# A change to a kernel

A Trainium2 kernel in raw Bass. Each change is traced through the code before it is run; then its result is given, and at the end why.

## The inputs

From the reference program:

~~~python
kernel_name = 'mk_gnn_preln_d2_gnn_r8_b52c8a'
~~~

The reference program's inputs, by name, type and shape:

~~~text
x: float32 [6250, 128]
src: int32 [106250]
dst: int32 [106250]
edge_attr_128: float32 [106250, 128]
edge_weight: float32 [106250]
L0_gnn_W_msg: float32 [384, 128]
L0_gnn_W_self: float32 [128, 128]
L1_gnn_W1_l: float32 [128, 128]
L1_gnn_b1_l: float32 [128]
L1_gnn_W1_r: float32 [128, 128]
L1_gnn_W2_l: float32 [128, 128]
L1_gnn_b2_l: float32 [128]
L1_gnn_W2_r: float32 [128, 128]
~~~

## The kernel

This version passes the check below. Parts that the changes do not touch are left out, as marked.

~~~python
from contextlib import ExitStack
import numpy as np
import concourse.bass as bass
from concourse import mybir
# ... lines 5 to 11 stand in the diff
E = 106250
D = 128
NB = 49
NP = NB * 128
NT = 831
EP = NT * 128
NV = 277
PADN = 6252
FAR = 30000
NWC = 13
# ... lines 22 to 27 stand in the diff
def node_span(e0, e1):
    lo = 0
    while lo < N and 17 * (lo + 1) + spread(lo + 1) <= e0:
        lo += 1
    hi = lo
    while hi < NP and 17 * hi - spread(hi) <= e1:
        hi += 1
    return lo, hi
def cover_blocks():
    out = []
    for g in range(NG):
        lo, hi = node_span(1536 * g, min(1536 * g + 1535, EP - 1))
        hi = min(hi, PADN + 1)
        out.append((lo // 128, min((hi + 127) // 128, NB)))
    out[-1] = (out[-1][0], NB)
    return out
def cand_start(w):
    return int(min(max((68 * w - 1030) // 128, 0), NT - NCAND))
CI, CIO, CI32, CP, CP32, CDUM, CTHR, CT0, CLB, CUB, CC1, CC2 = np.cumsum(
    [0, 128, 128, 32, 1, 1, 1, NWC, NWC, 1, 1, NWC]).tolist()
NCON = CC2 + NWC
KA, KB, KF, KL, KG, KH, KC = np.cumsum([0, 832, 831, 3, 3, 1, 1]).tolist()
NIDX = 2 * NT + NV + NG
NCHK = KC + NWC * NCAND
def constants():
# ... lines 53 to 56 left out
    c[:, CI32:CI32 + 32] = np.arange(32)
    c[:, CP] = p
    c[:, CP32] = p % 32
    c[:, CDUM] = NP + p
    cov = cover_blocks()
    c[:, CLB] = 0
    c[:, CUB] = NP
    for g, (a, b) in enumerate(cov):
        c[g, CLB] = 128 * a
        c[g, CUB] = 128 * b - 1
    for k in range(NWC):
        w = 128 * k + p
        t0 = np.array([cand_start(v) for v in w])
        c[:, CTHR + k] = 4 * w
# ... lines 71 to 74 left out
def layout(x, src, dst, ea, ew, wm, ws, w1l, b1, w1r, w2l, b2, w2r):
# ... lines 76 to 81 left out
    def fold(a):
        return np.ascontiguousarray(a.reshape(NV, 128, 3).transpose(1, 0, 2).reshape(128, NT))
    p = np.arange(128)
    chk = np.zeros((128, NCHK), np.int32)
    chk[:, KA:KA + 832] = dstf[(NT * p)[:, None] + np.arange(832)[None]]
    chk[:, KB:KB + 831] = dstf[(NT * p)[:, None] + 128 + np.arange(831)[None]]
    v = np.minimum(3 * p[:, None] + np.arange(3)[None], NV - 1)
    chk[:, KF:KF + 3] = dstp[384 * v]
    chk[:, KL:KL + 3] = dstp[384 * v + 383]
    g = np.minimum(p, NG - 1)
    chk[:, KG] = dstp[1536 * g]
    chk[:, KH] = dstp[np.minimum(1536 * g + 1535, EP - 1)]
    for k in range(NWC):
# ... lines 95 to 97 left out
    idx = np.zeros((128, NIDX), np.int32)
    idx[:, 0:NT] = fold(srcp)
    idx[:, NT:2 * NT] = fold(dstp)
    idx[:, 2 * NT:2 * NT + NV] = b3[None]
    b3p = np.concatenate([b3, b3[-1:].repeat(4 * NG - NV)])
    idx[:, 2 * NT + NV:2 * NT + NV + NG] = b3p.reshape(NG, 4).T[p // 32]
    return {
        "x": np.concatenate([x, np.zeros((NP - N, D), np.float32)]),
        "ea": np.concatenate([ea, np.zeros((pad, D), np.float32)]),
        "idx": idx,
        "ew": fold(ewp),
        "chk": chk,
        "con": constants(),
        "dsr": dstp.reshape(NT, 128),
        "rec": np.ascontiguousarray(np.stack([srcf, dstf], 1).reshape(-1, 1)),
        "eww": ewp.reshape(EP, 1),
        "wts": np.concatenate([ws, wm[0:D], wm[D:2 * D], wm[2 * D:], w1l.T, w1r.T, w2l.T, w2r.T], 1),
        "bia": np.ascontiguousarray(np.broadcast_to(np.concatenate([b1, b2])[None], (128, 2 * D))),
    }
def build(nc, A, out):
    ctx = ExitStack()
    def sb(name, shape, dt, where=ctx):
        return where.enter_context(nc.sbuf_tensor(name, shape, dt))
    def sem(name):
        return ctx.enter_context(nc.semaphore(name))
    def dram(name, shape, dt):
# ... lines 124 to 129 stand in the diff
    s2_d = dram("s2_d", (NP + 128, 128), F32)
    g1_d = dram("g1_d", (NP, D), F32)
    g2_d = dram("g2_d", (NP, D), F32)
    with ctx:
        ps = [ctx.enter_context(nc.psum_tensor(f"ps{i}", [128, 512], F32)) for i in range(8)]
        H = sb("H", [128, NB, D], F32)
        con = sb("con", [128, NCON], F32)
        idx = sb("idx", [128, NIDX], I32)
        ew = sb("ew", [128, NT], F32)
        W = sb("W", [128, 8, D], F32)
        bia = sb("bia", [128, 2, D], F32)
        flag = sb("flag", [1, 4], I32)
        ones = sb("ones", [128, 128], F32)
        st = sb("st", [128, 2, 7, 6], F32)
        mv = sb("mv", [128, 2, 7, 2], F32)
        ve = sb("ve", [128, 2, 7], F32)
        sd = sb("sd", [128, 2, 7], F32)
        rs = sb("rs", [128, 2, 7], F32)
        nm = sb("nm", [128, 2, 7], F32)
# ... lines 149 to 170 stand in the diff
        sdf = sb("sdf", [128, 1], F32, slo)
        sR = sb("sR", [128, 258], F32, slo)
        sdg = sb("sdg", [128, 128], F32, slo)
        sel = sb("sel", [128, 128], F32, slo)
        stp = sb("stp", [128, 128], F32, slo)
        sfm = sb("sfm", [128, 4], F32, slo)
        sid = sb("sid", [128, 1], I32, slo)
        sO = sb("sO", [128, 258], F32, slo)
        sT = sb("sT", [128, 384], F32, slo)
        sh = sb("sh", [128, 128], F32, slo)
        sx = sb("sx", [128, 128], F32, slo)
        sy = sb("sy", [128, 128], F32, slo)
        sst = sb("sst", [128, 6], F32, slo)
        smv = sb("smv", [128, 2], F32, slo)
        sv = sb("sv", [128, 8], F32, slo)
        slo.close()
# ... lines 187 to 193 stand in the diff
        s_wf = sem("s_wf")
        s_v = sem("s_v")
        s_vp = sem("s_vp")
        s_flag = sem("s_flag")
        s_ve = sem("s_ve")
        s_sq = sem("s_sq")
        s_rs = sem("s_rs")
        s_ln = sem("s_ln")
        s_hst = sem("s_hst")
        s_dc = sem("s_dc")
        s_pd = {g: sem(f"s_pd{g}") for g in (2, 4, 6)}
        s_go = {k: sem("s_go_" + k) for k in ("sp", "act", "dve", "pe", "pool")}
        chain = [0]
        def link(e, ins):
            chain[0] += 1
            ins.then_inc(s_dc, 1)
            e.wait_ge(s_dc, chain[0])
        def blocks(t):
            return t.rearrange("(b p) f -> p b f", p=128)
        hb = blocks(h_d)
        xb = blocks(A["x"])
        rec2 = A["rec"].rearrange("(e two) o -> e (two o)", two=2)
        def common_sp(e):
# ... lines 217 to 223 stand in the diff
            e.dma_start(bia[:, :, :], A["bia"].rearrange("p (k f) -> p k f", f=D)).then_inc(s_lw, 16)
            for c in range(7):
                e.wait_ge(s_ln, c + 1)
                e.dma_start(hb[:, 7 * c:7 * c + 7, :], H[:, 7 * c:7 * c + 7, :]).then_inc(s_hst, 16)
        def common_dve(e):
            e.memset(ones[:, :], 1.0).then_inc(s_dc, 1)
            chain[0] += 1
            e.wait_ge(s_ld, 32)
            thr = con[:, CTHR:CTHR + NWC]
            cand = chk[:, KC:KC + NWC * NCAND].rearrange("p (k c) -> p k c", c=NCAND)
            link(e, e.tensor_tensor(cnd[:, :, :], cand, thr.unsqueeze(2).broadcast_to([128, NWC, NCAND]), ALU.is_lt))
            link(e, e.tensor_reduce(cnt[:, :], cnd[:, :, :], AX.X, ALU.add))
            link(e, e.scalar_tensor_tensor(c1f[:, :], cnt[:, :], -1.0, con[:, CT0:CT0 + NWC], ALU.add, ALU.add))
            link(e, e.tensor_scalar(c1f[:, :], c1f[:, :], 0.0, None, ALU.max))
            e.tensor_copy(c1i[:, :], c1f[:, :]).then_inc(s_c1, 1)
            e.tensor_tensor(wv[:, 0:13], cnt[:, :], con[:, CC1:CC1 + NWC], ALU.is_lt)
            e.tensor_tensor(wv[:, 13:26], cnt[:, :], con[:, CC2:CC2 + NWC], ALU.is_gt)
            e.scalar_tensor_tensor(wv[:, 26:29], chk[:, KL:KL + 3], -31.0, chk[:, KF:KF + 3], ALU.add, ALU.is_gt)
            e.tensor_tensor(wv[:, 29:30], chk[:, KG:KG + 1], con[:, CLB:CLB + 1], ALU.is_lt)
            e.tensor_tensor(wv[:, 30:31], chk[:, KH:KH + 1], con[:, CUB:CUB + 1], ALU.is_gt)
            link(e, e.tensor_tensor(ck1[:, 0:831], chk[:, KA:KA + 831], chk[:, KA + 1:KA + 832], ALU.is_gt))
            e.tensor_reduce(wv[:, 31:32], ck1[:, 0:831], AX.X, ALU.add)
            e.tensor_scalar(ck2[:, 0:831], chk[:, KA:KA + 831], 2, None, ALU.arith_shift_right)
            link(e, e.tensor_scalar(ck3[:, 0:831], chk[:, KB:KB + 831], 2, None, ALU.arith_shift_right))
            link(e, e.tensor_tensor(ck1[:, 0:831], ck2[:, 0:831], ck3[:, 0:831], ALU.is_equal))
            link(e, e.tensor_reduce(wv[:, 32:33], ck1[:, 0:831], AX.X, ALU.add))
# ... lines 250 to 256 stand in the diff
                for b in range(7):
                    last = e.bn_aggr(mv[:, i, b, :], st[:, i, b, :])
                link(e, last)
                e.tensor_scalar(ve[:, i, :], mv[:, i, :, 1], EPS, None, ALU.add).then_inc(s_ve, 1)
            def scale(c):
                i = c % 2
                e.wait_ge(s_sq, c + 1)
                link(e, e.reciprocal(rs[:, i, :], sd[:, i, :]))
                link(e, e.tensor_tensor(tm[:, i, :], rs[:, i, :], rs[:, i, :], ALU.mult))
                link(e, e.tensor_tensor(tm[:, i, :], tm[:, i, :], ve[:, i, :], ALU.mult))
                link(e, e.tensor_scalar(tm[:, i, :], tm[:, i, :], -0.5, 1.5, ALU.mult, ALU.add))
                if c >= 2:
                    e.wait_ge(s_ln, c - 1)
                link(e, e.tensor_tensor(rs[:, i, :], rs[:, i, :], tm[:, i, :], ALU.mult))
                e.scalar_tensor_tensor(nm[:, i, :], mv[:, i, :, 0], -1.0, rs[:, i, :], ALU.mult, ALU.mult)\
                    .then_inc(s_rs, 1)
            stats(0)
            for c in range(7):
                if c + 1 < 7:
                    stats(c + 1)
                if c == 1:
                    e.wait_ge(s_vp, 1)
                    e.tensor_copy(flag[0:1, 0:1], ps[7][0:1, 0:1]).then_inc(s_flag, 1)
                scale(c)
                if c == 3:
                    e.wait_ge(s_rf, 16 * NWC)
                    link(e, e.tensor_tensor(rcm[:, :, :], rows[:, :, :],
                                            thr.unsqueeze(2).broadcast_to([128, NWC, 128]), ALU.is_lt))
                    link(e, e.tensor_reduce(cnt[:, :], rcm[:, :, :], AX.X, ALU.add))
                    link(e, e.scalar_tensor_tensor(c1f[:, :], c1f[:, :], 128.0, cnt[:, :], ALU.mult, ALU.add))
                    e.tensor_scalar(pos[:, :], c1f[:, :], 2.0, None, ALU.mult).then_inc(s_pos, 1)
        def common_act(e):
            def root(c):
                e.wait_ge(s_ve, c + 1)
                e.activation(sd[:, c % 2, :], ve[:, c % 2, :], ACT.Sqrt).then_inc(s_sq, 1)
            def apply(c):
                e.wait_ge(s_rs, c + 1)
                for b in range(7):
                    last = e.activation(H[:, 7 * c + b, :], H[:, 7 * c + b, :], ACT.Relu,
                                        bias=nm[:, c % 2, b:b + 1], scale=rs[:, c % 2, b:b + 1])
                last.then_inc(s_ln, 1)
# ... lines 298 to 302 left out
        def common_pe(e):
            e.wait_ge(s_v, 1)
            e.matmul(ps[7][0:1, 0:1], vt[:, 0:1], ones[:, 0:1], start=True, stop=True).then_inc(s_vp, 1)
        def common_pool(e):
# ... lines 307 to 311 left out
            for k in range(NWC):
                e.indirect_dma_start(win[:, k, :], None, A["rec"], bass.IndirectOffsetOnAxis(pos[:, k:k + 1], 0))\
                    .then_inc(s_wf, 16)
        def choose(e, general, direct):
            e.wait_ge(s_flag, 1)
            bad = e.value_load(flag[0:1, 0:1], min_val=0, max_val=1 << 24)
            with e.If(bad > 0):
                general(e)
            with e.Else():
                direct(e)
        def turns():
# ... lines 323 to 365 left out
            def mm(o, n, lhs, rhs, start, stop):
                return ("pe", lambda e, b: e.matmul(ps[3][:, o:o + n], lhs, rhs, start=start, stop=stop,
                                                    skip_group_check=True))
# ... lines 369 to 408 left out
            last = sage(s2_d, g2_d, 6) + [
# ... lines 410 to 432 left out
        def general(me):
            def run(e):
                if me in ("sp", "pool"):
                    e.wait_ge(s_hst, 16 * 7)
                if me == "pool":
                    e.wait_ge(s_wf, 16 * NWC)
                if me == "pe":
                    e.wait_ge(s_lw, 32)
                if me == "dve":
                    e.wait_ge(s_wf, 16 * NWC)
                    e.wait_ge(s_ln, 7)
                    e.wait_ge(s_lw, 32)
                groups = turns()
                def body(g, n, steps, i):
                    for s, (who, f) in enumerate(steps):
                        if who == me:
                            if g + s:
                                e.wait_ge(s_go[me], 16)
                                e.sem_clear(s_go[me])
                            ins = f(e, i)
                            if who == "pool":
                                ins.then_inc(s_pd[g], 16)
                                own = sum(w == "pool" for w, _ in steps)
                                nth = sum(w == "pool" for w, _ in steps[:s + 1])
                                e.wait_ge(s_pd[g], i * (16 * own) + 16 * nth)
                                e.sem_inc(s_go[steps[(s + 1) % len(steps)][0]], 16)
                            elif s + 1 < len(steps):
                                ins.then_inc(s_go[steps[s + 1][0]], 16)
                            elif n == 1:
                                ins.then_inc(s_go[groups[g + 1][1][0][0] if g + 1 < len(groups) else "sp"], 16)
                            else:
                                ins.then_inc(s_go[steps[0][0]], 16)
                for g, (n, steps) in enumerate(groups):
                    if any(who == me for who, _ in steps):
                        if n == 1:
                            body(g, n, steps, 0)
                        else:
                            with e.Fori(0, n) as i:
                                body(g, n, steps, i)
                    if n > 1 and steps[0][0] == me and groups[g + 1][1][0][0] != me:
                        e.wait_ge(s_go[me], 16)
                        e.sem_clear(s_go[me])
                        e.sem_inc(s_go[groups[g + 1][1][0][0]], 16)
# ... lines 476 to 505 stand in the diff
    import concourse.bacc as bacc
    from concourse.bass_utils import run_bass_kernel_spmd
    arrays = {"in_" + k: np.ascontiguousarray(v) for k, v in layout(*[np.asarray(inputs[k]) for k in NAMES]).items()}
    nc = bacc.Bacc("TRN2", target_bir_lowering=False, num_devices=1)
    A = {k[3:]: nc.dram_tensor(k, v.shape, mybir.dt.from_np(v.dtype), kind="ExternalInput").ap()
         for k, v in arrays.items()}
    out = nc.dram_tensor("out", (N, D), F32, kind="ExternalOutput").ap()
    build(nc, A, out)
    r = run_bass_kernel_spmd(nc, [arrays], core_ids=[0])
    return r.results[0]["out"]
~~~

## The check

Each version is built for the chip and then run in the instruction-level simulator with its race detector on. The run must end, and the outputs must be finite and agree with the reference within bounds. A version can fail by a data race, a semaphore race, a deadlock, NaN or inf, wrong values, a read of memory that it has not written, or a refusal by the build. The simulator fills memory that was never written with NaN and refuses most reads of bytes that still belong to an earlier tile. The race detector takes semaphore waits and drains, with what follows from them, as order. Queue order serves between TensorE's matmuls and transposes, except in the row-tile case below; on another engine it does not order a compute instruction's write after an earlier compute instruction's read, whatever the distance. It also counts as data races, when nothing orders them, two engines on one PSUM bank and 32-partition quadrant, reads included; two matmuls from different row tiles of one tiling mode into one bank and quadrant; and two Pool instructions in which different Q7 cores both read or both write the same 16 partitions, the cores being counted from each operand's start partition. A wait on an engine's compute instruction covers its earlier compute instructions. Most reads of SBUF or PSUM bytes last written under another tensor's name are refused, padding included.

## Change 1, to the kernel above

~~~diff
--- before.py
+++ after.py
@@ -5,7 +5,9 @@
 from concourse.alu_op_type import AluOpType as ALU
 F32 = mybir.dt.float32
 I32 = mybir.dt.int32
+F32R = mybir.dt.float32r
 BF16 = mybir.dt.bfloat16
+U8 = mybir.dt.uint8
 ACT = mybir.ActivationFunctionType
 AX = mybir.AxisListType
 N = 6250
@@ -22,6 +24,14 @@
 NCAND = 18
 NG = 70
 EPS = 1e-5
+ND = 3
+NPR = 8
+NCOV = 6
+NU = 4
+NK = 3
+QG = 7
+NPAIR = 784
+NCH = 25
 def spread(n):
     f = min(max(n / N, 0.0), 1.0)
     return 6.0 * (2 * 50000 * f * (1 - f)) ** 0.5 + 60
@@ -124,6 +134,7 @@
         return nc.dram_tensor(name, shape, dt, kind="Internal").ap()
     h_d = dram("h_d", (NP, D), F32)
     x1_d = dram("x1_d", (NP, D), F32)
+    c_d = dram("c_d", (NCH, 128, NB, 256), U8)
     cnt_d = dram("cnt_d", (NWC * 512, 1), F32)
     s0_d = dram("s0_d", (NP + 128, 258), F32)
     s1_d = dram("s1_d", (NP + 128, 128), F32)
@@ -149,22 +160,65 @@
         tm = sb("tm", [128, 2, 7], F32)
         ident = con[:, CI:CI + 128]
         iota = con[:, CIO:CIO + 128]
+        cnt = sb("cnt", [128, NWC], F32)
+        c1f = sb("c1f", [128, NWC], F32)
+        c1i = sb("c1i", [128, NWC], I32)
+        wv = sb("wv", [128, 64], F32)
+        vt = sb("vt", [128, 1], F32)
+        pos = sb("pos", [128, NWC], I32)
+        invc = sb("invc", [128, NB], F32)
+        drel = sb("drel", [128, NT], F32)
+        l0 = ExitStack()
+        Dt = sb("Dt", [128, ND, 12, 257], F32, l0)
+        Sw = sb("Sw", [128, ND, 12, 32], F32, l0)
+        Pt = sb("Pt", [128, NPR, 257], F32, l0)
+        AB = sb("AB", [128, 2, 257], F32, l0)
+        Tb = sb("Tb", [128, 2, 384], F32, l0)
+        OH = sb("OH", [128, 2, NCOV, 128], F32, l0)
+        xt = sb("xt", [128, 3, 128], F32, l0)
+        x1 = sb("x1", [128, 3, 128], F32, l0)
+        tt = sb("tt", [128, 2, 128], F32, l0)
+        rowid = sb("rowid", [128, NG], F32, l0)
+        keyT = sb("keyT", [128, NWC * 128], F32, l0)
+        remT = sb("remT", [128, NWC * 128], F32, l0)
+        i196 = sb("i196", [128, 196], BF16, l0)
+        i128 = sb("i128", [128, 128], BF16, l0)
+        Jt = sb("Jt", [128, 8, 196], BF16, l0)
+        Rt = sb("Rt", [128, 8, 128], BF16, l0)
+        cn49 = sb("cn49", [NB, 128], F32, l0)
+        cnq = sb("cnq", [128, NWC, 4], F32, l0)
+        late = ExitStack()
+        Cb = sb("Cb", [128, 2, NB, 256], U8, late)
+        late.close()
+        early = ExitStack()
+        rows = sb("rows", [128, NWC, 128], I32, early)
+        rcm = sb("rcm", [128, NWC, 128], F32, early)
+        win = sb("win", [128, NWC, 256], I32, early)
+        wdl = sb("wdl", [128, NWC, 128], F32, early)
+        wky = sb("wky", [128, NWC, 128], F32, early)
+        early.close()
+        l0.close()
         pre = ExitStack()
         chk = sb("chk", [128, NCHK], I32, pre)
         ck1 = sb("ck1", [128, 832], F32, pre)
         ck2 = sb("ck2", [128, 832], I32, pre)
         ck3 = sb("ck3", [128, 832], I32, pre)
         cnd = sb("cnd", [128, NWC, NCAND], F32, pre)
-        cnt = sb("cnt", [128, NWC], F32, pre)
-        c1f = sb("c1f", [128, NWC], F32, pre)
-        c1i = sb("c1i", [128, NWC], I32, pre)
-        wv = sb("wv", [128, 64], F32, pre)
-        vt = sb("vt", [128, 1], F32, pre)
-        rows = sb("rows", [128, NWC, 128], I32, pre)
-        rcm = sb("rcm", [128, NWC, 128], F32, pre)
-        pos = sb("pos", [128, NWC], I32, pre)
-        win = sb("win", [128, NWC, 256], I32, pre)
         pre.close()
+        l1 = ExitStack()
+        hi = sb("hi", [128, NB, D], F32R, l1)
+        lo = sb("lo", [128, NB, D], F32R, l1)
+        Ut = sb("Ut", [128, NU, QG, 512], U8, l1)
+        Kt = sb("Kt", [128, NK, QG, 512], F32R, l1)
+        aT = sb("aT", [128, 2, 512], F32, l1)
+        hT = sb("hT", [128, 2, 128], F32, l1)
+        ut = sb("ut", [128, 2, 128], F32, l1)
+        xe = sb("xe", [128, 2, 128], F32, l1)
+        x2 = sb("x2", [128, 3, 128], F32, l1)
+        mxs = sb("mxs", [128, NB], F32, l1)
+        sms = sb("sms", [128, NB], F32, l1)
+        lns = sb("lns", [128, NB], F32, l1)
+        l1.close()
         slo = ExitStack()
         sdt = sb("sdt", [128, 2], I32, slo)
         swt = sb("swt", [128, 1], F32, slo)
@@ -187,7 +241,7 @@
         s_ld = sem("s_ld")
         s_li = sem("s_li")
         s_lw = sem("s_lw")
-        s_x = [sem(f"s_x{i}") for i in range(7)]
+        s_xc = [sem(f"s_xc{i}") for i in range(7)]
         s_c1 = sem("s_c1")
         s_rf = sem("s_rf")
         s_pos = sem("s_pos")
@@ -217,7 +271,7 @@
             e.dma_start(con[:, :], A["con"]).then_inc(s_ld, 16)
             e.dma_start(chk[:, :], A["chk"]).then_inc(s_ld, 16)
             for c in range(7):
-                e.dma_start(H[:, 7 * c:7 * c + 7, :], xb[:, 7 * c:7 * c + 7, :]).then_inc(s_x[c], 16)
+                e.dma_start(H[:, 7 * c:7 * c + 7, :], xb[:, 7 * c:7 * c + 7, :]).then_inc(s_xc[c], 16)
             e.dma_start(idx[:, :], A["idx"]).then_inc(s_li, 16)
             e.dma_start(ew[:, :], A["ew"]).then_inc(s_li, 16)
             e.dma_start(W[:, :, :], A["wts"].rearrange("p (k f) -> p k f", f=D)).then_inc(s_lw, 16)
@@ -250,7 +304,7 @@
             e.tensor_reduce(vt[:, :], wv[:, 0:33], AX.X, ALU.add).then_inc(s_v, 1)
             def stats(c):
                 i = c % 2
-                e.wait_ge(s_x[c], 16)
+                e.wait_ge(s_xc[c], 16)
                 for b in range(7):
                     last = e.bn_stats(st[:, i, b, :], H[:, 7 * c + b, :])
                 link(e, last)
@@ -476,30 +530,574 @@
                 if me == "sp":
                     e.wait_ge(s_go[me], 16)
             return run
-        plain = {}
-        for k in ("sp", "act", "pe", "dve", "pool"):
-            plain[k] = general(k)
+        tasks = []
+        def task(**parts):
+            tasks.append(parts)
+        cover = cover_blocks()
+        first = [min(g for g in range(NG) if cover[g][0] <= b < cover[g][1]) for b in range(NB)]
+        final = [max(g for g in range(NG) if cover[g][0] <= b < cover[g][1]) for b in range(NB)]
+        assert max(final[b] - first[b] + 1 for b in range(NB)) <= NCOV
+        thr = con[:, CTHR:CTHR + NWC]
+        s_ga = [sem(f"s_ga{i}") for i in range(ND)]
+        s_ea = [sem(f"s_ea{i}") for i in range(ND)]
+        s_xt = [sem(f"s_xt{i}") for i in range(3)]
+        s_xs = [sem(f"s_xs{i}") for i in range(3)]
+        s_cs = [sem(f"s_cs{i}") for i in range(2)]
+        s_one, s_sw, s_p1, s_pe, s_oh, s_p2, s_ab, s_tr, s_tb, s_li0, s_rd, s_x1, s_q2, s_r2, s_h1 = [
+            sem(n) for n in ("s_one", "s_sw", "s_p1", "s_pe", "s_oh", "s_p2", "s_ab", "s_tr", "s_tb", "s_li0", "s_rd",
+                             "s_x1", "s_q2", "s_r2", "s_h1")]
+        s_tab, s_tt, s_te, s_cn, s_cr, s_jr, s_cm, s_ce = [
+            sem(n) for n in ("s_tab", "s_tt", "s_te", "s_cn", "s_cr", "s_jr", "s_cm", "s_ce")]
+        def group_tiles(g):
+            return min(12, NT - 12 * g)
+        def whole(used, unit, n):
+            return unit * (used // n + 1)
+        def tables(e):
+            T = [128, NWC, 128]
+            e.wait_ge(s_li, 32)
+            base = idx[:, 2 * NT:2 * NT + NV]
+            e.tensor_tensor(drel[:, :].rearrange("p (v j) -> p v j", j=3),
+                            idx[:, NT:2 * NT].rearrange("p (v j) -> p v j", j=3),
+                            base.unsqueeze(2).broadcast_to([128, NV, 3]), ALU.subtract)
+            e.tensor_scalar(rowid[:, :], idx[:, 2 * NT + NV:2 * NT + NV + NG], con[:, CP32:CP32 + 1], None, ALU.add)
+            e.tensor_copy(i128[:, :], iota)
+            e.tensor_copy(i196[:, 0:128], iota)
+            e.tensor_scalar(i196[:, 128:196], iota[:, 0:68], 128.0, None, ALU.add)
+            link(e, e.memset(Dt[:, :, :, 256:257], 1.0))
+            e.sem_inc(s_one, 1)
+        def tables2(e):
+            T = [128, NWC, 128]
+            e.wait_ge(s_wf, 16 * NWC)
+            w = win[:, :, :].rearrange("p k (s two) -> p k s two", two=2)
+            link(e, e.tensor_tensor(wdl[:, :, :], w[:, :, :, 1], thr.unsqueeze(2).broadcast_to(T), ALU.subtract))
+            for j in range(4):
+                link(e, e.tensor_scalar(wky[:, :, :], wdl[:, :, :], float(j), None, ALU.is_equal))
+                link(e, e.tensor_reduce(cnq[:, :, j], wky[:, :, :], AX.X, ALU.add))
+            e.sem_inc(s_cn, 1)
+            link(e, e.tensor_scalar(wky[:, :, :], wdl[:, :, :], 3.0, 512.0, ALU.is_gt, ALU.mult))
+            link(e, e.tensor_tensor(wdl[:, :, :], wdl[:, :, :], wky[:, :, :], ALU.add))
+            link(e, e.tensor_scalar(rows[:, :, :], w[:, :, :, 0], 7, 2, ALU.arith_shift_right,
+                                    ALU.logical_shift_left))
+            link(e, e.tensor_tensor(wdl[:, :, :], wdl[:, :, :], rows[:, :, :], ALU.add))
+            link(e, e.tensor_scalar(rows[:, :, :], w[:, :, :, 0], 127, None, ALU.bitwise_and))
+            link(e, e.tensor_copy(wky[:, :, :], rows[:, :, :]))
+            e.sem_inc(s_tab, 1)
+        def cnt_out(e):
+            e.wait_ge(s_cn, 1)
+            e.dma_start(cnt_d.rearrange("(k p j) o -> p k (j o)", p=128, j=4), cnq[:, :, :]).then_inc(s_cr, 16)
+            e.wait_ge(s_cr, 16)
+            e.dma_start(cn49[:, :], cnt_d[0:NP, :].rearrange("(b p) o -> b (p o)", p=128)).then_inc(s_cr, 16)
+        def cnt_flip(e):
+            e.wait_ge(s_cr, 32)
+            e.wait_ge(s_te, 8)
+            e.transpose(ps[7][:, 0:NB], cn49[:, :], ident[0:NB, 0:NB]).then_inc(s_tt, 1)
+        def cnt_inv(e):
+            e.wait_ge(s_tt, 9)
+            link(e, e.tensor_scalar(invc[:, :], ps[7][:, 0:NB], 1.0, None, ALU.max))
+            link(e, e.reciprocal(invc[:, :], invc[:, :]))
+        task(dve=tables)
+        task(dve=tables2, sp=cnt_out)
+        def flip_tables(i):
+            src, dst = ((wdl, keyT), (wky, remT))[i % 2]
+            k0 = 4 * (i // 2)
+            n = min(4, NWC - k0)
+            def pe(e):
+                if i == 0:
+                    e.wait_ge(s_tab, 1)
+                if i >= 1:
+                    e.wait_ge(s_te, i)
+                for k in range(n):
+                    last = e.transpose(ps[7][:, 128 * k:128 * k + 128], src[:, k0 + k, :], ident)
+                last.then_inc(s_tt, 1)
+            def act(e):
+                e.wait_ge(s_tt, i + 1)
+                e.activation(dst[:, 128 * k0:128 * (k0 + n)], ps[7][:, 0:128 * n], ACT.Copy).then_inc(s_te, 1)
+            task(pe=pe, act=act)
+        def load_group(g):
+            s = g % ND
+            def sp(e):
+                if g >= ND:
+                    e.wait_ge(s_p1, g - ND + 1)
+                n = group_tiles(g)
+                for v in range(n // 3):
+                    e0 = 1536 * g + 384 * v
+                    e.dma_start(Dt[:, s, 3 * v:3 * v + 3, 128:256],
+                                A["ea"][e0:e0 + 384, :].rearrange("(p j) f -> p j f", j=3)).then_inc(s_ea[s], 16)
+            def pool(e):
+                if g == 0:
+                    e.wait_ge(s_hst, 16 * 7)
+                    e.wait_ge(s_li, 32)
+                if g >= ND:
+                    e.wait_ge(s_p1, g - ND + 1)
+                for t in range(group_tiles(g)):
+                    c = 12 * g + t
+                    e.indirect_dma_start(Dt[:, s, t, 0:128], None, h_d, bass.IndirectOffsetOnAxis(idx[:, c:c + 1], 0))\
+                        .then_inc(s_ga[s], 16)
+            def dve(e):
+                if g >= ND:
+                    e.wait_ge(s_p1, g - ND + 1)
+                for t in range(group_tiles(g)):
+                    c = 12 * g + t
+                    last = e.tensor_scalar(Sw[:, s, t, :], con[:, CI32:CI32 + 32], drel[:, c:c + 1], ew[:, c:c + 1],
+                                           ALU.is_equal, ALU.mult)
+                last.then_inc(s_sw, 1)
+            task(sp=sp, pool=pool, dve=dve)
+        def level1(g):
+            s = g % ND
+            nw = group_tiles(g) // 3
+            def pe(e):
+                if g == 0:
+                    e.wait_ge(s_one, 1)
+                e.wait_ge(s_ga[s], 192 * (g // ND) + 16 * group_tiles(g))
+                e.wait_ge(s_ea[s], 64 * (g // ND) + 16 * nw)
+                e.wait_ge(s_sw, g + 1)
+                if g >= 2:
+                    e.wait_ge(s_pe, g - 1)
+                for j in range(3):
+                    for i in range(nw):
+                        t = 3 * i + j
+                        last = e.matmul(ps[g % 2][32 * i:32 * i + 32, 0:257], Sw[:, s, t, :], Dt[:, s, t, :],
+                                        start=(j == 0), stop=(j == 2), skip_group_check=True)
+                last.then_inc(s_p1, 1)
+            def act(e):
+                e.wait_ge(s_p1, g + 1)
+                if g >= NPR:
+                    gone = sum(first[b] <= g - NPR for b in range(NB))
+                    assert all(final[b] < g for b in range(gone))
+                    e.wait_ge(s_p2, gone)
+                e.activation(Pt[0:32 * nw, g % NPR, :], ps[g % 2][0:32 * nw, 0:257], ACT.Copy).then_inc(s_pe, 1)
+            task(pe=pe, act=act)
+        def block_sum(b):
+            gs = range(first[b], final[b] + 1)
+            def rows_in(g):
+                return 32 * (group_tiles(g) // 3)
+            def dve(e):
+                if b >= 2:
+                    e.wait_ge(s_p2, b - 1)
+                for i, g in enumerate(gs):
+                    n = rows_in(g)
+                    last = e.tensor_scalar(OH[0:n, b % 2, i, :], iota[0:n, :], 128.0 * b, rowid[0:n, g:g + 1],
+                                           ALU.add, ALU.is_equal)
+                last.then_inc(s_oh, 1)
+            def pe(e):
+                e.wait_ge(s_oh, b + 1)
+                e.wait_ge(s_pe, final[b] + 1)
+                if b >= 1:
+                    e.wait_ge(s_ab, b)
+                for i, g in enumerate(gs):
+                    n = rows_in(g)
+                    last = e.matmul(ps[2][:, 0:257], OH[0:n, b % 2, i, :], Pt[0:n, g % NPR, :],
+                                    start=(i == 0), stop=(i == len(gs) - 1))
+                last.then_inc(s_p2, 1)
+            def act(e):
+                e.wait_ge(s_p2, b + 1)
+                if b >= 2:
+                    e.wait_ge(s_tr, b - 1)
+                    e.wait_ge(s_rd, b - 1)
+                e.activation(AB[:, b % 2, :], ps[2][:, 0:257], ACT.Copy).then_inc(s_ab, 1)
+            def sp(e):
+                if b >= 3:
+                    e.wait_ge(s_rd, b - 2)
+                e.dma_start(xt[:, b % 3, :], A["x"][128 * b:128 * b + 128, :]).then_inc(s_xt[b % 3], 16)
+            task(dve=dve, pe=pe, act=act, sp=sp)
+        def block_flip(b):
+            def pe(e):
+                if b == 0:
+                    e.wait_ge(s_ln, 7)
+                e.wait_ge(s_ab, b + 1)
+                if b >= 1:
+                    e.wait_ge(s_tb, b)
+                for o, t in enumerate((AB[:, b % 2, 0:128], AB[:, b % 2, 128:256], H[:, b, :])):
+                    last = e.transpose(ps[3][:, 128 * o:128 * o + 128], t, ident)
+                last.then_inc(s_tr, 1)
+            def act(e):
+                e.wait_ge(s_tr, b + 1)
+                if b >= 2:
+                    e.wait_ge(s_li0, b - 1)
+                e.activation(Tb[:, b % 2, :], ps[3][:, 0:384], ACT.Copy).then_inc(s_tb, 1)
+            task(pe=pe, act=act)
+        def block_mix(b):
+            def pe(e):
+                if b == 0:
+                    e.wait_ge(s_lw, 32)
+                e.wait_ge(s_tb, b + 1)
+                if b >= 1:
+                    e.wait_ge(s_rd, b)
+                T = Tb[:, b % 2, :]
+                e.matmul(ps[4][:, 0:256], T[:, 256:384], W[:, 0:2, :].rearrange("p k f -> p (k f)"), start=True,
+                         stop=False, skip_group_check=True)
+                e.matmul(ps[4][:, 0:128], T[:, 0:128], W[:, 2, :], start=False, stop=False, skip_group_check=True)
+                e.matmul(ps[4][:, 0:128], T[:, 128:256], W[:, 3, :], start=False, stop=True, skip_group_check=True)\
+                    .then_inc(s_li0, 1)
+            def dve(e):
+                i = b % 2
+                e.wait_ge(s_li0, b + 1)
+                e.wait_ge(s_xt[b % 3], whole(b, 16, 3))
+                if b == 0:
+                    e.wait_ge(s_ln, 7)
+                link(e, e.scalar_tensor_tensor(tt[:, i, :], ps[4][:, 128:256], AB[:, i, 256:257], xt[:, b % 3, :],
+                                               ALU.mult, ALU.add))
+                if b >= 3:
+                    e.wait_ge(s_xs[b % 3], 16 * (b // 3))
+                    e.wait_ge(s_h1, b - 2)
+                link(e, e.tensor_tensor(x1[:, b % 3, :], tt[:, i, :], ps[4][:, 0:128], ALU.add))
+                e.sem_inc(s_rd, 1)
+                link(e, e.bn_stats(st[:, i, 0, :], x1[:, b % 3, :]))
+                link(e, e.bn_aggr(mv[:, i, 0, :], st[:, i, 0, :]))
+                if b >= 2:
+                    e.wait_ge(s_q2, b - 1)
+                e.tensor_scalar(ve[:, i, 0:1], mv[:, i, 0, 1:2], EPS, None, ALU.add).then_inc(s_x1, 1)
+            def sp(e):
+                e.wait_ge(s_x1, b + 1)
+                e.dma_start(x1_d[128 * b:128 * b + 128, :], x1[:, b % 3, :]).then_inc(s_xs[b % 3], 16)
+            def act(e):
+                e.wait_ge(s_x1, b + 1)
+                if b >= 2:
+                    e.wait_ge(s_r2, b - 1)
+                e.activation(sd[:, b % 2, 0:1], ve[:, b % 2, 0:1], ACT.Sqrt).then_inc(s_q2, 1)
+            task(pe=pe, dve=dve, sp=sp, act=act)
+        def block_norm(b):
+            i = b % 2
+            def dve(e):
+                e.wait_ge(s_q2, b + 1)
+                if b >= 2:
+                    e.wait_ge(s_h1, b - 1)
+                link(e, e.reciprocal(rs[:, i, 0:1], sd[:, i, 0:1]))
+                link(e, e.scalar_tensor_tensor(tm[:, i, 0:1], rs[:, i, 0:1], ve[:, i, 0:1], rs[:, i, 0:1],
+                                               ALU.mult, ALU.mult))
+                link(e, e.tensor_scalar(tm[:, i, 0:1], tm[:, i, 0:1], -0.5, 1.5, ALU.mult, ALU.add))
+                link(e, e.tensor_tensor(rs[:, i, 0:1], rs[:, i, 0:1], tm[:, i, 0:1], ALU.mult))
+                e.scalar_tensor_tensor(nm[:, i, 0:1], mv[:, i, 0, 0:1], -1.0, rs[:, i, 0:1], ALU.mult, ALU.mult)\
+                    .then_inc(s_r2, 1)
+            def act(e):
+                e.wait_ge(s_r2, b + 1)
+                if b == 0:
+                    e.wait_ge(s_hst, 16 * 7)
+                e.activation(H[:, b, :], x1[:, b % 3, :], ACT.Relu, bias=nm[:, i, 0:1], scale=rs[:, i, 0:1])\
+                    .then_inc(s_h1, 1)
+            task(dve=dve, act=act)
+        def count_pair(k):
+            ws = (2 * k, 2 * k + 1)
+            def dve(e):
+                if k == 0:
+                    e.wait_ge(s_te, 8)
+                if k >= 4:
+                    e.wait_ge(s_cm, k - 3)
+                for w in ws:
+                    e.tensor_scalar(Jt[:, w % 8, :], i196[:, :], keyT[:, w:w + 1], None, ALU.is_equal)
+                    last = e.tensor_scalar(Rt[:, w % 8, :], i128[:, :], remT[:, w:w + 1], None, ALU.is_equal)
+                last.then_inc(s_jr, 1)
+            def pe(e):
+                e.wait_ge(s_jr, k + 1)
+                if k >= 2:
+                    e.wait_ge(s_ce, k - 1)
+                for j, w in enumerate(ws):
+                    last = e.matmul(ps[5 + k % 2][:, 196 * j:196 * j + 196], Rt[:, w % 8, :], Jt[:, w % 8, :],
+                                    start=True, stop=True)
+                last.then_inc(s_cm, 1)
+            def act(e):
+                c, o = k // 32, 8 * (k % 32)
+                e.wait_ge(s_cm, k + 1)
+                if k % 32 == 0 and c >= 2:
+                    e.wait_ge(s_cs[c % 2], 16 * (c // 2))
+                e.activation(Cb[:, c % 2, :, o:o + 8].rearrange("p q (w d) -> p q w d", d=4),
+                             ps[5 + k % 2][:, 0:392].rearrange("p (w q d) -> p q w d", w=2, d=4),
+                             ACT.Copy).then_inc(s_ce, 1)
+            def sp(e):
+                c = k // 32
+                e.wait_ge(s_ce, k + 1)
+                n = 256 if c < NCH - 1 else 128
+                e.dma_start(c_d[c][:, :, 0:n], Cb[:, c % 2, :, 0:n]).then_inc(s_cs[c % 2], 16)
+            if k % 32 == 31 or k == NPAIR - 1:
+                task(dve=dve, pe=pe, act=act, sp=sp)
+            else:
+                task(dve=dve, pe=pe, act=act)
+        pair = [0]
+        def pairs_to(n):
+            while pair[0] < min(n, NPAIR):
+                count_pair(pair[0])
+                pair[0] += 1
+        G0 = 4
+        for g in range(ND):
+            load_group(g)
+        for i in range(8):
+            flip_tables(i)
+        for g in range(NG):
+            level1(g)
+            if g + ND < NG:
+                load_group(g + ND)
+            quota = [max(0, round(NPAIR * (g - G0 + (i + 1) / 4) / (NG - 2 - G0))) for i in range(4)]
+            pairs_to(quota[0])
+            for b in [b for b in range(NB) if final[b] == g]:
+                block_sum(b)
+                pairs_to(quota[1])
+                block_flip(b)
+                pairs_to(quota[2])
+                block_mix(b)
+                pairs_to(quota[3])
+                block_norm(b)
+            pairs_to(quota[3])
+            if g == 1:
+                task(pe=cnt_flip, dve=cnt_inv)
+        assert pair[0] == NPAIR
+        s_u = [sem(f"s_u{i}") for i in range(NU)]
+        s_ka, s_kv, s_dm, s_hl, s_hv, s_ht, s_he, s_ge, s_ll, s_y, s_mx, s_ex, s_lg, s_v2, s_o, s_xr = [
+            sem(n) for n in ("s_ka", "s_kv", "s_dm", "s_hl", "s_hv", "s_ht", "s_he", "s_ge", "s_ll", "s_y", "s_mx",
+                             "s_ex", "s_lg", "s_v2", "s_o", "s_xr")]
+        s_xl = [sem(f"s_xl{i}") for i in range(3)]
+        s_out = sem("s_out")
+        NQG = NB // QG
+        CH = [(512 * c, min(512, NP - 512 * c)) for c in range(13)]
+        NI = NQG * len(CH)
+        def caster(i):
+            return "dve" if i % 7 in (1, 3, 5) else "act"
+        nth = []
+        for i in range(2 * NI):
+            nth.append(sum(caster(j) == caster(i) for j in range(i)) + 1)
+        def cast_done(e, i):
+            e.wait_ge(s_kv if caster(i) == "dve" else s_ka, nth[i])
+        def place(i):
+            L, r = divmod(i, NI)
+            return L, r // NQG, r % NQG
+        def load_counts(i):
+            L, c, qg = place(i)
+            def sp(e):
+                if i == 0:
+                    e.wait_ge(s_cs[0], 16 * 13)
+                    e.wait_ge(s_cs[1], 16 * 12)
+                    e.wait_ge(s_h1, NB)
+                if i >= NU:
+                    cast_done(e, i - NU)
+                n = CH[c][1]
+                for h in range((n + 255) // 256):
+                    m = min(256, n - 256 * h)
+                    last = e.dma_start(Ut[:, i % NU, :, 256 * h:256 * h + m],
+                                       c_d[2 * c + h][:, QG * qg:QG * qg + QG, 0:m]).then_inc(s_u[i % NU], 16)
+            task(sp=sp)
+        ucount = {}
+        tot = [0] * NU
+        for i in range(2 * NI):
+            n = CH[place(i)[1]][1]
+            tot[i % NU] += 16 * ((n + 255) // 256)
+            ucount[i] = tot[i % NU]
+        def cast(i):
+            L, c, qg = place(i)
+            n = CH[c][1]
+            src = Ut[:, i % NU, :, 0:n]
+            dst = Kt[:, i % NK, :, 0:n]
+            def go(e):
+                e.wait_ge(s_u[i % NU], ucount[i])
+                if i >= NK:
+                    e.wait_ge(s_dm, i - NK + 1)
+                if caster(i) == "dve":
+                    e.tensor_copy(dst, src).then_inc(s_kv, 1)
+                else:
+                    e.activation(dst, src, ACT.Copy).then_inc(s_ka, 1)
+            task(**{caster(i): go})
+        def split(L, j):
+            n = 7 * L + j
+            sl = slice(7 * j, 7 * j + 7)
+            def act(e):
+                if n == 0:
+                    e.wait_ge(s_h1, NB)
+                    for k in range(3):
+                        e.wait_ge(s_xs[k], 16 * len(range(k, NB, 3)))
+                    e.wait_ge(s_cs[0], 16 * 13)
+                    e.wait_ge(s_cs[1], 16 * 12)
+                if j == 0 and L == 1:
+                    e.wait_ge(s_y, NB)
+                    e.wait_ge(s_dm, NI)
+                e.activation(hi[:, sl, :], H[:, sl, :], ACT.Copy).then_inc(s_hl, 1)
+            def dve(e):
+                if n == 0:
+                    e.wait_ge(s_h1, NB)
+                    for k in range(3):
+                        e.wait_ge(s_xs[k], 16 * len(range(k, NB, 3)))
+                    e.wait_ge(s_cs[0], 16 * 13)
+                    e.wait_ge(s_cs[1], 16 * 12)
+                if j == 0 and L == 1:
+                    e.wait_ge(s_y, NB)
+                    e.wait_ge(s_dm, NI)
+                e.wait_ge(s_hl, n + 1)
+                e.tensor_tensor(lo[:, sl, :], H[:, sl, :], hi[:, sl, :].bitcast(F32), ALU.subtract)\
+                    .then_inc(s_hv, 1)
+            task(act=act, dve=dve)
+        def dense(i):
+            L, c, qg = place(i)
+            n = CH[c][1]
+            k = L * len(CH) + c
+            def pe(e):
+                cast_done(e, i)
+                if c == 0:
+                    e.wait_ge(s_hv, 7 * L + qg + 1)
+                if qg == 0 and k >= 2:
+                    e.wait_ge(s_ge, k - 1)
+                for j in range(QG):
+                    q = QG * qg + j
+                    for part in (hi, lo):
+                        last = e.matmul(ps[k % 2][:, 0:n], part[:, q, :], Kt[:, i % NK, j, 0:n],
+                                        start=(q == 0 and part is hi), stop=(q == NB - 1 and part is lo))
+                last.then_inc(s_dm, 1)
+            task(pe=pe)
+        def take(L, c):
+            k = L * len(CH) + c
+            n = CH[c][1]
+            def dve(e):
+                e.wait_ge(s_dm, NQG * (k + 1))
+                if k >= 2:
+                    e.wait_ge(s_ll, L * NB + 4 * c - 4 if c >= 1 else NB - 1)
+                e.tensor_copy(aT[:, k % 2, 0:n], ps[k % 2][:, 0:n]).then_inc(s_ge, 1)
+            task(dve=dve)
+        def turn_h(L, b):
+            m = L * NB + b
+            def pe(e):
+                if m >= 1:
+                    e.wait_ge(s_he, m)
+                e.transpose(ps[2][:, 0:128], H[:, b, :], ident).then_inc(s_ht, 1)
+            def act(e):
+                e.wait_ge(s_ht, m + 1)
+                if m >= 2:
+                    e.wait_ge(s_ll, m - 1)
+                e.activation(hT[:, m % 2, :], ps[2][:, 0:128], ACT.Copy).then_inc(s_he, 1)
+            def sp(e):
+                if b >= 3:
+                    e.wait_ge(s_v2, b - 2)
+                e.dma_start(x2[:, b % 3, :], x1_d[128 * b:128 * b + 128, :]).then_inc(s_xl[b % 3], 16)
+            if L == 0:
+                task(pe=pe, act=act)
+            else:
+                task(pe=pe, act=act, sp=sp)
+        def apply_w(L, b):
+            m = L * NB + b
+            c = b // 4
+            k = L * len(CH) + c
+            wl = 4 + 2 * L
+            def pe(e):
+                e.wait_ge(s_he, m + 1)
+                e.wait_ge(s_ge, k + 1)
+                if m >= 2:
+                    e.wait_ge(s_y, m - 1)
+                o = 128 * (b % 4)
+                p = ps[3 + m % 2]
+                e.matmul(p[:, 0:128], aT[:, k % 2, o:o + 128], W[:, wl, :], start=True, stop=True)
+                e.matmul(p[:, 128:256], hT[:, m % 2, :], W[:, wl + 1, :], start=True, stop=True).then_inc(s_ll, 1)
+            def dve(e):
+                p = ps[3 + m % 2]
+                e.wait_ge(s_ll, m + 1)
+                u = ut[:, m % 2, :]
+                link(e, e.scalar_tensor_tensor(u, p[:, 0:128], invc[:, b:b + 1], bia[:, L, :], ALU.mult, ALU.add))
+                if L == 0:
+                    link(e, e.tensor_tensor(u, u, p[:, 128:256], ALU.add))
+                    e.tensor_scalar(H[:, b, :], u, 0.0, None, ALU.max).then_inc(s_y, 1)
+                else:
+                    link(e, e.tensor_tensor(u, u, p[:, 128:256], ALU.add))
+                    e.sem_inc(s_y, 1)
+                    e.tensor_reduce(mxs[:, b:b + 1], u, AX.X, ALU.max, negate=True).then_inc(s_mx, 1)
+                    e.wait_ge(s_xl[b % 3], whole(b, 16, 3))
+                    e.wait_ge(s_mx, b + 1)
+                    e.scalar_tensor_tensor(H[:, b, :], u, mxs[:, b:b + 1], x2[:, b % 3, :], ALU.add, ALU.add)\
+                        .then_inc(s_v2, 1)
+            def act(e):
+                e.wait_ge(s_mx, b + 1)
+                if b >= 2:
+                    e.wait_ge(s_ex, b - 1)
+                e.activation(xe[:, b % 2, :], ut[:, m % 2, :], ACT.Exp, bias=mxs[:, b:b + 1],
+                             accum_out=sms[:, b:b + 1]).then_inc(s_ex, 1)
+            if L == 0:
+                task(pe=pe, dve=dve)
+            else:
+                task(pe=pe, dve=dve, act=act)
+        def finish(j, b0, b1):
+            def act(e):
+                e.wait_ge(s_ex, b1)
+                e.activation(lns[:, b0:b1], sms[:, b0:b1], ACT.Ln).then_inc(s_lg, 1)
+            def dve(e):
+                e.wait_ge(s_lg, j + 1)
+                e.wait_ge(s_v2, b1)
+                for b in range(b0, b1):
+                    last = e.tensor_scalar(H[:, b, :], H[:, b, :], lns[:, b:b + 1], None, ALU.subtract)
+                last.then_inc(s_o, 1)
+            def sp(e):
+                e.wait_ge(s_o, j + 1)
+                full = min(b1, NB - 1)
+                if full > b0:
+                    e.dma_start(blocks(out[128 * b0:128 * full, :]), H[:, b0:full, :]).then_inc(s_out, 16)
+                if b1 == NB:
+                    e.dma_start(out[128 * (NB - 1):N, :], H[0:N - 128 * (NB - 1), NB - 1, :]).then_inc(s_out, 16)
+            task(act=act, dve=dve, sp=sp)
+        for i in range(NU):
+            load_counts(i)
+        for j in range(7):
+            split(0, j)
+        todo = []
+        nfin = [0]
+        ncast = [0]
+        def casts_to(n):
+            while ncast[0] < min(n, 2 * NI):
+                cast(ncast[0])
+                if ncast[0] + NU < 2 * NI:
+                    load_counts(ncast[0] + NU)
+                ncast[0] += 1
+        for L in range(2):
+            for c in range(len(CH)):
+                k = L * len(CH) + c
+                for qg in range(NQG):
+                    i = NQG * k + qg
+                    casts_to(i + NK - 1)
+                    dense(i)
+                    for _ in range(2):
+                        if todo:
+                            todo.pop(0)()
+                take(L, c)
+                while todo:
+                    todo.pop(0)()
+                bs = list(range(4 * c, min(4 * c + 4, NB)))
+                turn_h(L, bs[0])
+                for b in bs:
+                    if b + 1 in bs:
+                        todo.append(lambda L=L, b=b: turn_h(L, b + 1))
+                    todo.append(lambda L=L, b=b: apply_w(L, b))
+                if L == 1 and c % 2 == 1:
+                    def fin(c=c):
+                        finish(nfin[0], 4 * c - 4, 4 * c + 4)
+                        nfin[0] += 1
+                    todo.append(fin)
+            while todo:
+                todo.pop(0)()
+            if L == 0:
+                for j in range(7):
+                    split(1, j)
+        finish(nfin[0], 48, 49)
+        nfin[0] += 1
+        def direct(me):
+            def run(e):
+                for parts in tasks:
+                    if me in parts:
+                        parts[me](e)
+                if me == "sp":
+                    e.wait_ge(s_out, 16 * nfin[0])
+            return run
         with nc.Block() as block:
             @block.sync
             def _(e):
                 common_sp(e)
-                plain["sp"](e)
+                choose(e, general("sp"), direct("sp"))
             @block.scalar
             def _(e):
                 common_act(e)
-                plain["act"](e)
+                choose(e, general("act"), direct("act"))
             @block.tensor
             def _(e):
                 common_pe(e)
-                plain["pe"](e)
+                choose(e, general("pe"), direct("pe"))
             @block.gpsimd
             def _(e):
                 common_pool(e)
-                plain["pool"](e)
+                choose(e, general("pool"), direct("pool"))
             @block.vector
             def _(e):
                 common_dve(e)
-                plain["dve"](e)
+                choose(e, general("dve"), direct("dve"))
 NAMES = ["x", "src", "dst", "edge_attr_128", "edge_weight", "L0_gnn_W_msg", "L0_gnn_W_self", "L1_gnn_W1_l",
          "L1_gnn_b1_l", "L1_gnn_W1_r", "L1_gnn_W2_l", "L1_gnn_b2_l", "L1_gnn_W2_r"]
 def kernel(**inputs):
~~~

### Trace

1. Diff, hunk by hunk.
 - Names `F32R`, `U8`, and constants ND=3, NPR=8, NCOV=6, NU=4, NK=3, QG=7, NPAIR=784, NCH=25.
 - DRAM `c_d` (25,128,49,256) U8.
 - SBUF: `cnt`..`drel` become permanent. `l0` holds Dt..cnq, with `late` (Cb) and `early` (rows..wky) stacked above it. `pre`, `l1` (hi, lo, Ut, Kt, aT, ...) and `slo` reuse the base of `l0`.
 - `s_x` is renamed `s_xc` in its declaration, load and wait.
 - The direct path: task list, about 60 semaphores, all eight banks.
 - The block now calls `choose(e, general, direct)` per engine.

2. Space. Permanent: H 25088, con 1380, idx 8036, ew 3324, W 4096, bia 1024, drel 3324, small ones; about 48192 B. `l0` is 85352 B and `early` 39936 B, so the peak is about 173480 B. `l1` is 116812 B, giving 165004 B. Both lie well under 208 KiB.

3. Does `pre` collide with rows/win, which are live at the same time? `pre` is 7620+3·3328+936 = 18540 B, inside Dt (37008 B). `early` starts 85352 B up. Dt is written only after every engine's `e.wait_ge(s_flag, 1)`, and the flag copy comes after every chk/ck read on DVE. Closed.

4. `link` counts at build time. Could `general("dve")` advance `chain` in the If branch, so that the Else branch waits too high? `body` runs steps in `Fori` and signals with `s_go`; no link appears in the printed lines. The step bodies are left out, so nothing is concluded against it.

5. tables2. Window start `pos` is the first edge with dst >= 4w, so `wdl` >= 0. Values above 3 gain 512 and cannot match `i196` (0..195, exact in bf16). Each step is linked. Flips: i=0..7 use k0=0,4,8,12 with n=4,4,4,1, and PE waits `s_te >= i`. Bank 7's earlier DVE read precedes `s_tab`. Good.

6. level1. g=0 waits `s_ga[0]` 192, `s_ea[0]` 64, `s_sw` 1. g=69 has 3 tiles, s=0: `192*23+16*3` and `64*23+16`, matching 23 full earlier groups in slot 0. Start flags go to separate quadrants 32i, and the zero region is per bank and quadrant, as the Trainium skill's PSUM page states, so the interleaving keeps the sums. Pt reuse: blocks with first <= g-8 are awaited through `s_p2`, and the assertion keeps them in earlier tasks.

7. block_sum/flip/mix/norm. Banks 2, 3, 4 are each guarded by the evacuation count (`s_ab >= b`, `s_tb >= b`, `s_rd >= b`). AB reuse waits `s_tr` and `s_rd` >= b-1. x1 reuse at b>=3 waits `s_xs[b%3] >= 16*(b//3)` and `s_h1 >= b-2`. For b=48 that is 256, covering stores 0,3,..,45 only. The stores of 46, 47 and 48 are awaited nowhere in this phase.

8. count_pair. Jt/Rt slots repeat every 4 pairs and k waits `s_cm >= k-3`. Banks 5/6 wait `s_ce >= k-1`. Chunk 2 waits `s_cs[0] >= 16`. Last k=783: c=24, o=120, n=128; totals are 13 and 12 stores. Cb overlays rows, rcm and part of win, whose last reads come before `s_jr`. Closed by that chain.

9. Bytes of the second phase, from the `l0` base. `l0`: Dt 0-37008, Sw -41616, Pt -49840, AB -51896, Tb -54968, OH -61112, xt -62648, x1 62648-64184, tt -65208. `l1`: hi 0-25088, lo -50176, Ut 50176-64512 with slots of 3584 B, so slot 3 is 60928-64512. All of x1 lies under Ut slot 3. Rounding each size up to 32 B moves x1 to 62688-64224, still inside.

10. Question: is the first write to Ut slot 3 ordered after every access of x1? The writer is `load_counts(3)`: n=512, two DMAs covering all 3584 B on 128 partitions. Its order comes from `load_counts(0)`: `s_cs[0]` 208, `s_cs[1]` 192, `e.wait_ge(s_h1, NB)`; i=3 is below NU, so it adds no wait.
 - ACT's Relu read of x1: covered by `s_h1 >= 49`.
 - DVE's reads: covered, since `s_r2` follows them.
 - sp's DMA read `e.dma_start(x1_d[...], x1[:, b % 3, :]).then_inc(s_xs[b % 3], 16)` for b = 46, 47, 48: needs `s_xs[1]` 256, `s_xs[2]` 256, `s_xs[0]` 272. sp waits for none of them.

11. Is there a transitive path? `s_h1 = 49` follows from `s_r2`, `s_q2`, `s_x1`. The store is a side branch from `s_x1`, which nobody in that chain awaits. DVE at b=48 waits only for `s_xs[0] >= 256`. The `s_cs` waits concern Cb stores. The full `s_xs` waits stand only in `split` (ACT and DVE, n == 0), whose tasks come after the four loads and do not hold sp back. Both transfers being issued from sp does not help: the Trainium skill's DMA page says nothing orders DMAs across the 16 engines and the completion semaphore is the ordering to use. The fault stays open: an unordered read and write of the same SBUF bytes.

12. Other overlays. Kt over Jt, Rt, keyT, Cb: the casts wait `s_u`, which follows sp's `s_cs` and `s_h1` waits. hi/lo over Dt, Sw, Pt: `s_h1 >= 49` implies `s_p2` and `s_p1`. xt: its loads were awaited by DVE. cnq and cn49: done through `s_cr` and `s_tt`. bia on DVE: ordered through PE's `s_lw` wait and `s_ll`.

13. Dense part. Cast 3 waits `s_dm >= 1`; dense(i) waits for cast i. With `casts_to(i+2)`, cast i+1 waits for dense(i-2), already emitted. Banks k%2 wait `s_ge >= k-1`. U8 input cast to F32R and `hi`/`lo` in F32R match the moving operand's dtype. No cycle found. A K=32 matmul in the last block sums starts at row 0 in another tiling mode than K=128, so it is not two row tiles of one mode.

14. Weighing. The main path is ordered, and no earlier certain fault appears. The last three x1 stores against the first load into Ut slot 3 have no ordering wait on any schedule. The forecast is that the race detector reports a data race there.

Verdict before the run: it fails with a data race (chance of passing: 15 in 100).

### Result

The version passed the check.

## Why change 1 passed

A near version deadlocked:

~~~text
DeadlockException: Deadlock detected!
simulate(): machine quiescent with 42 timeline(s) still parked — deadlock:
  core 0 I-10148: parked on SemWait { wait: SyncWait { sync_type: semaphore, id: 178, ant_name: Some("s_he"), wait_mode: sem_ge_imm, wait_value: Some(3), wait_reg: None }, receive_overhead_ns: 29 }
  core 0 I-23113: parked on SemWait { wait: SyncWait { sync_type: semaphore, id: 180, ant_name: Some("s_ll"), wait_mode: sem_ge_imm, wait_value: Some(1), wait_reg: None }, recei
~~~

From that version to this one:

~~~diff
--- before.py
+++ after.py
@@ -1046,11 +1046,15 @@
                     casts_to(i + NK - 1)
                     dense(i)
-                    if todo:
-                        todo.pop(0)()
+                    for _ in range(2):
+                        if todo:
+                            todo.pop(0)()
                 take(L, c)
                 while todo:
                     todo.pop(0)()
-                for b in range(4 * c, min(4 * c + 4, NB)):
-                    turn_h(L, b)
+                bs = list(range(4 * c, min(4 * c + 4, NB)))
+                turn_h(L, bs[0])
+                for b in bs:
+                    if b + 1 in bs:
+                        todo.append(lambda L=L, b=b: turn_h(L, b + 1))
                     todo.append(lambda L=L, b=b: apply_w(L, b))
                 if L == 1 and c % 2 == 1:
~~~

The easiest place to break was the handshake between `turn_h` and `apply_w`. In `turn_h`, ACT for m >= 2 waits `e.wait_ge(s_ll, m - 1)`, because `hT` has two slots. PE waits `e.wait_ge(s_he, m)` before it reuses bank 2, and `s_ll` rises only in PE's part of `apply_w`.

The near version called `turn_h` for all four blocks of a chunk and only queued the `apply_w` calls. PE's transpose for m=3 then waited for `s_he` 3. ACT's copy for m=2 waited for `s_ll` 1. The matmul raising it stood behind that transpose on PE. The message prints exactly these two waits.

Here `turn_h(L, bs[0])` runs first, and the list then holds `turn_h(L, b + 1)` before `apply_w(L, b)`. The order is turn 0, turn 1, apply 0, turn 2, apply 1, turn 3, apply 2, apply 3. ACT's third copy needs `s_ll` 1, and apply 0 is already ahead on PE. `while todo` empties the list before the next chunk's first turn. `take` fits too: for c >= 1 it waits for `L * NB + 4 * c - 4` applies, which an earlier drain emitted.

The rule comes from the code: the work that a wait needs must not stand, on the signalling engine's queue, behind an instruction that itself depends on that wait. `for _ in range(2)` changes only how fast the list empties.

The trace in hindsight. The conclusion of step 11 and the forecast of step 14 went wrong. The facts of steps 9 and 10 hold: the byte overlap of `x1` with `Ut` slot 3 recounts correctly, and sp has no wait for the last `s_xs` stores. The run reported no race, so the missing wait did not support the forecast that the detector would report one. The check's printed rules do not say how two DMAs of one queue are treated; acceptance of their queue order is likely the reason.

Step 11 took from the DMA page only that nothing orders DMAs across the engines and that the completion semaphore does. The page also maps both 128-partition transfers onto engines the same way, starts descriptors in order within one engine's queue, and ends an earlier read by the time a later descriptor completes. That weakens the claimed overwrite of a pending read, though it states no guarantee that the later write starts afterwards. The simulator pass does not settle this for a chip.

Step 13 wrote "No cycle found" after following only casts and banks. No step visited `turn_h` and `apply_w`; running m=0 to 3 on PE and ACT would have shown both the danger and the order that removes it.

To carry over. When work for two-slot buffers is deferred through a list, write out each engine's emitted order for the first four items and check that every wait is met by work ahead of it. For a write after a read by two DMAs of one queue, compare how their partitions map to engines before calling a race certain.
